# A change to a kernel

A Trainium2 kernel in raw Bass. Each change is traced through the code before it is run; then its result is given, and at the end why.

## The inputs

From the reference program:

~~~python
kernel_name = 'mk_macaron_d2_jaxref_r4_a1a2ec'
~~~

The reference program's inputs, by name, type and shape:

~~~text
L0_attn_x: float32 [8, 512, 256]
L0_attn_Wv: float32 [256, 256]
L0_attn_Wk: float32 [256, 256]
L0_attn_bk: float32 [256]
L0_attn_Wq: float32 [256, 256]
L0_attn_bq: float32 [256]
L0_attn_Wo: float32 [256, 256]
L0_ffn_w_gate: float32 [704, 256]
L0_ffn_w_up: float32 [704, 256]
L0_ffn_w_down: float32 [256, 704]
L1_attn_wq: float32 [256, 256]
L1_attn_aq: float32 [16, 256]
L1_attn_bq: float32 [256, 16]
L1_attn_wk: float32 [256, 256]
L1_attn_ak: float32 [16, 256]
L1_attn_bk: float32 [256, 16]
L1_attn_wv: float32 [256, 256]
L1_attn_av: float32 [16, 256]
L1_attn_bv: float32 [256, 16]
L1_attn_wo: float32 [256, 256]
L1_attn_ao: float32 [16, 256]
L1_attn_bo: float32 [256, 16]
L1_ffn_gamma_x: float32 [256]
L1_ffn_gamma_slot: float32 [256]
L1_ffn_slot_embeds: float32 [8, 128, 256]
L1_ffn_w1: float32 [256, 1024]
L1_ffn_w2: float32 [1024, 256]
~~~

## The kernel

This version passes the check below. Parts that the changes do not touch are left out, as marked.

~~~python
from contextlib import ExitStack
import numpy as np
import concourse.bass as bass
from concourse import mybir
B, T, D, P = 8, 512, 256, 128
NT = T // P
F, FC = 704, 6
FH = F // 2
NS, HID = 1024, 1024
NH, HD = 16, 16
DECAY = 0.99
BETA = DECAY ** P
C_ID, C_ROW, C_MASK, C_VB, C_NEG = 0, 128, 256, 384, 385
C_ALL = 513
DEBUG = []
LAB = ['']
def shape_constants():
    i = np.arange(P, dtype=np.float64)
    c = np.zeros((P, C_ALL), np.float64)
    c[:, C_ID:C_ID + P] = np.eye(P)
    c[:, C_ROW:C_ROW + P] = DECAY ** i[None, :]
    c[:, C_MASK:C_MASK + P] = np.where(i[:, None] <= i[None, :], DECAY ** (-i[:, None]), 0.0)
    c[:, C_VB] = DECAY * DECAY ** (P - 1 - i)
    c[:, C_NEG:C_NEG + P] = np.where(i[None, :] <= i[:, None], 0.0, -1e30)
    return c.astype(np.float32)
class Node:
    __slots__ = ("en", "fn", "deps", "sem", "by", "value", "cost", "end", "lab", "start")
    def __init__(self, en, fn, deps, sem, by, value=None):
        self.en, self.fn, self.deps, self.sem, self.by, self.value = en, fn, deps, sem, by, value
        self.lab = LAB[0]
class Cost:
    def __init__(self, en):
        self.en = en
    def each(self, out, rate):
        n = 1
        for d in out.shape[1:]:
            n *= d
        return n * rate
    def matmul(self, out, l, r, **kw):
        return self.each(out, 1.72 if l.dtype == mybir.dt.float32 else 0.43) + 3
    def transpose(self, out, src, ident):
        return 58
    def activation(self, out, *args, **kw):
        return 230 + self.each(out, 0.84)
    def vec(self, out, rate=1.05):
        if self.en == "pool":
            return 120 + self.each(out, 3.0)
        return 80 + self.each(out, rate)
    def tensor_copy(self, out, *args):
        return self.vec(out)
    def tensor_tensor(self, *args):
        return self.vec(args[0])
    def tensor_scalar(self, out, *args):
        return self.vec(out, 0.55)
    def scalar_tensor_tensor(self, out, *args):
        return self.vec(out)
    def tensor_reduce(self, out, src, *args, **kw):
        return self.vec(src)
    def reciprocal(self, out, *args):
        return self.vec(out)
    def bn_stats(self, out, src):
        return self.vec(src)
    def bn_aggr(self, out, src):
        return self.vec(src)
    def memset(self, out, *args):
        return self.vec(out)
    def dma_start(self, *args, **kw):
        return 600
ENGINES = ("pe", "act", "dve", "pool", "sp")
class Program:
    def __init__(self, nc, ctx):
        self.nc, self.ctx = nc, ctx
        self.sem = {n: ctx.enter_context(nc.semaphore("s_" + n)) for n in ENGINES}
        self.chains = {}
        self.dma_count = {}
        self.chain = None
    def on(self, chain):
        self.chain = self.chains.setdefault(chain, {n: [] for n in ENGINES})
    def op(self, en, fn, *deps, sig=True):
        n = Node(en, fn, flat(deps), en if sig else None, 1)
        self.chain[en].append(n)
        return n
    def dma(self, sem, fn, *deps):
        if sem not in self.sem:
            self.sem[sem] = self.ctx.enter_context(self.nc.semaphore("d_" + sem))
            self.dma_count[sem] = 0
        self.dma_count[sem] += 16
        n = Node("sp", fn, flat(deps), sem, 16, self.dma_count[sem])
        self.chain["sp"].append(n)
        return n
    def mark(self):
        out = []
        for n in ("pe", "act", "dve", "pool"):
            if self.chain[n]:
                last = self.chain[n][-1]
                last.sem = last.sem or n
                out.append(last)
        return out
    def merge(self, names):
        cost = {n: Cost(n) for n in ENGINES}
        at = {(c, n): 0 for c in names for n in ENGINES}
        free = {n: 0.0 for n in ENGINES}
        self.queue = {n: [] for n in ENGINES}
        for c in names:
            for n in ENGINES:
                for x in self.chains[c][n]:
                    x.end = None
        left = sum(len(self.chains[c][n]) for c in names for n in ENGINES)
        while left:
            best = None
            for rank, c in enumerate(names):
                for n in ENGINES:
                    q, i = self.chains[c][n], at[c, n]
                    if i >= len(q):
                        continue
                    start = free[n]
                    for d in q[i].deps:
                        if d.end is None:
                            start = None
                            break
                        if d.end > start:
                            start = d.end
                    if start is not None and (best is None or (start, rank) < best[0]):
                        best = ((start, rank), c, n, q[i])
            (start, _), c, n, x = best
            t = x.fn(cost[n]) if x.fn else 0
            free[n] = start + t
            x.start, x.cost = start, t
            x.end = start + t + (2000 if n == "sp" else 180 if n == "pe" else 100)
            self.queue[n].append(x)
            at[c, n] += 1
            left -= 1
        for n in ENGINES:
            v = 0
            for x in self.queue[n]:
                if x.sem == n:
                    v += 1
                    x.value = v
        return max(free.values())
    def play(self, en, eng):
        seen = {}
        for x in self.queue[en]:
# ... lines 143 to 149 left out
            if x.fn is not None:
                ins = x.fn(eng)
                if x.sem:
                    ins.then_inc(self.sem[x.sem], x.by)
def flat(x):
    if x is None:
        return []
    if isinstance(x, Node):
        return [x]
    return [t for y in x for t in flat(y)]
class Buf:
    def __init__(self, t):
        self.t = t
        self.rd = []
    def __getitem__(self, k):
        return self.t[k]
class Ring:
    def __init__(self, bufs):
        self.bufs, self.n = bufs, 0
    def take(self):
        b = self.bufs[self.n % len(self.bufs)]
        self.n += 1
        return b
def build(nc, a):
    f32, f32r, bf16, f16, u32 = (mybir.dt.float32, mybir.dt.float32r, mybir.dt.bfloat16,
                                 mybir.dt.float16, mybir.dt.uint32)
    ALU, ACT, AX = mybir.AluOpType, mybir.ActivationFunctionType, mybir.AxisListType.X
    ctx = ExitStack()
    with ctx:
        g = Program(nc, ctx)
        op, dma = g.op, g.dma
        def alloc(st, name, shape, dt):
            return Buf(st.enter_context(nc.sbuf_tensor(name, shape, dt)))
        def bc(ap, n):
            return ap.unsqueeze(len(ap.shape)).broadcast_to(list(ap.shape) + [n])
        cst = alloc(ctx, "cst", [P, C_ALL], f32)
        idb = alloc(ctx, "idb", [P, 2, P], bf16)
# ... lines 187 to 191 left out
        ident = cst[:, C_ID:C_ID + P]
        psum = ctx.enter_context(nc.psum_tensor("psum", [P, 8, 512], f32))
        def banks(lo, n, k):
            out = []
            for i in range(lo, lo + n, k):
                b = Buf(psum)
                b.i, b.k = i, k
                out.append(b)
            return Ring(out)
        def free_after(ring, *toks):
            for b in ring.bufs:
                b.rd = [[y.rd for y in z.bufs] if isinstance(z, Ring) else z for z in toks]
            return ring
        def pv(b):
            return psum[:, b.i:b.i + b.k, :].rearrange("p a n -> p (a n)")
        def layout_F0(st):
            return {"wgu": [alloc(st, f"wgu{s}", [P, 2, 2 * F], f32r) for s in "hl"],
                    "wd": [alloc(st, f"wd{s}", [P, FC, D], f32r) for s in "hl"]}
        def layout_F0_work(st, c, w):
            r = dict(w)
            r["xh"] = alloc(st, f"f0xh{c}", [P, 2, D], f32)
            r["xT"] = [alloc(st, f"f0xT{s}{c}", [P, 2, 2 * P], f32r) for s in "hl"]
            r["h"] = alloc(st, f"f0h{c}", [P, FC * P], f32)
            r["Y"] = alloc(st, f"f0Y{c}", [P, F], f32)
            r["M"] = alloc(st, f"f0M{c}", [P, F], f32)
            r["hT"] = [alloc(st, f"f0hT{s}{c}", [P, FC * P], f32r) for s in "hl"]
            r["sc"] = alloc(st, f"f0sc{c}", [P, 2, F // 16], f32)
            return r
        def layout_A0(st):
# ... lines 221 to 231 left out
            r["vf"] = Ring([alloc(st, f"a0vf{i}", [P, 2, D], f32) for i in range(2)])
            r["v"] = Ring([[alloc(st, f"a0v{s}{i}", [P, 2, D], f32r) for s in "hl"] for i in range(2)])
            r["af"] = Ring([alloc(st, f"a0af{i}", [P, P], f32) for i in range(2)])
            r["a"] = Ring([[alloc(st, f"a0a{s}{i}", [P, P], f32r) for s in "hl"] for i in range(2)])
            r["S"] = alloc(st, "a0S", [P, 2, D], f32)
            r["Sr"] = Ring([[alloc(st, f"a0S{s}{i}", [P, 2, D], f32r) for s in "hl"] for i in range(2)])
            r["yT"] = [alloc(st, f"a0yT{s}", [P, 2, T], f32r) for s in "hl"]
            return r
        def layout_A1(st):
            r = {}
            for n in ("q", "k", "v", "o"):
                r["w" + n] = [alloc(st, f"a1w{n}{s}", [P, 2, D], f32r) for s in "hl"]
            r["xh"] = alloc(st, "a1xh", [P, NT, D], f32)
            r["xT"] = [alloc(st, f"a1xT{s}", [P, 2, T], f32r) for s in "hl"]
            r["st"] = Ring([[alloc(st, f"a1st{s}{i}", [P, T], f16) for s in "hl"] for i in range(2)])
            r["Q"] = alloc(st, "a1Q", [P, 8, T], f16)
            r["K"] = alloc(st, "a1K", [P, 8, T], f16)
            flatv = alloc(st, "a1V", [P, NT * NH * 49], bf16)
            r["V"] = Buf(flatv[:, :].rearrange("p (t h n) -> p t h n", t=NT, h=NH))
            r["vw"] = flatv[:, 0:3072].bitcast(f32).rearrange("p (a n) -> p a n", a=3)
            r["P"] = Ring([alloc(st, f"a1P{i}", [P, T], f32) for i in range(3)])
            r["PT"] = Ring([alloc(st, f"a1PT{i}", [P, 2, T], f16) for i in range(2)])
            r["nm"] = Ring([alloc(st, f"a1nm{i}", [P, 1], f32) for i in range(6)])
            r["ri"] = Ring([alloc(st, f"a1ri{i}", [P, 8], f32) for i in range(2)])
            return r
        def layout_F1(st):
            r = {}
            r["se"] = [alloc(st, f"f1se{s}", [P, 2, NS], f16) for s in "hl"]
            r["w1"] = [alloc(st, f"f1w1{s}", [P, 2, HID], f16) for s in "hl"]
            r["w2"] = [alloc(st, f"f1w2{s}", [P, 8, D], f16) for s in "hl"]
            r["gx"] = Buf(cst[:, C_ROW:C_ROW + D])
            r["xn"] = [alloc(st, f"f1xn{s}", [P, NT, D], f16) for s in "hl"]
            r["xT"] = [alloc(st, f"f1xT{s}", [P, 2, T], f16) for s in "hl"]
            r["L"] = alloc(st, "f1L", [P, NT, NS], f32)
            r["e1"] = Ring([[alloc(st, f"f1e{s}{i}", [P, NT, 2 * P], f16) for s in "hl"] for i in range(2)])
            r["eT"] = [alloc(st, f"f1eT{s}", [P, 8, T], f16) for s in "hl"]
            r["d"] = Ring([alloc(st, f"f1d{i}", [P, 2, 512], f32) for i in range(2)])
            r["sl"] = [alloc(st, f"f1sl{s}", [P, 2, NS], f16) for s in "hl"]
            r["slrd"] = [None] * 4
            r["g"] = Ring([alloc(st, f"f1g{i}", [P, 2, 2 * P], f32) for i in range(2)])
            r["hT"] = [alloc(st, f"f1hT{s}", [P, 8, 2 * P], f16) for s in "hl"]
            r["pr"] = [alloc(st, f"f1pr{s}", [P, 8, D], f16) for s in "hl"]
            r["ms"] = alloc(st, "f1ms", [P, NT], f32)
            r["s2"] = Ring([alloc(st, f"f1s2{i}", [P, 2, NT], f32) for i in range(2)])
            r["mn"] = alloc(st, "f1mn", [P, 8], f32)
            r["s1"] = alloc(st, "f1s1", [P, 2, 8], f32)
            return r
        st1, st2, st3 = ExitStack(), ExitStack(), ExitStack()
        w0 = layout_F0(st1)
        FA = layout_F0_work(st1, "A", w0)
        FCW = layout_F0_work(st2, "C", w0)
# ... lines 283 to 285 left out
        A1 = layout_A1(st3)
        F1 = layout_F1(st3)
        def mm(out, l, r, start, stop):
            return lambda e: e.matmul(out, l, r, start=start, stop=stop)
        def group(out, terms, *deps, more=None):
            tok = None
            for n, (l, r) in enumerate(terms):
                last = n == len(terms) - 1
                tok = op("pe", mm(out, l, r, n == 0, last and more is None), *(deps if n == 0 else ()),
                         sig=last and more is None)
            if more is not None:
                tok = op("pe", mm(*more, False, True))
            return tok
        def three(lh, ll, rh, rl):
            return [(lh, rh), (lh, rl), (ll, rh)]
        def tr(out, src, *deps, sig=False):
            n = src.shape[0]
            return op("pe", lambda e: e.transpose(out, src, ident[:n, :n]), *deps, sig=sig)
        def split(src, hi, lo, *deps, scale=None, hi_en="act"):
            h32 = hi.bitcast(f32) if hi.dtype == f32r else hi
            if scale is None:
                th = (op("act", lambda e: e.activation(hi, src, ACT.Copy), *deps) if hi_en == "act" else
                      op(hi_en, lambda e: e.tensor_copy(hi, src), *deps))
                tl = op("dve", lambda e: e.tensor_tensor(lo, src, h32, ALU.subtract), th, *deps)
            else:
                th = op("act", lambda e: e.activation(hi, src, ACT.Copy, scale=scale), *deps)
                tl = op("dve", lambda e: e.scalar_tensor_tensor(lo, src, scale, h32, ALU.mult, ALU.subtract), th, *deps)
            return [th, tl]
        g.on("B")
        t_cst = dma("cst", lambda e: e.dma_start(cst[:, :], a["consts"]))
        x_d = a["L0_attn_x"].rearrange("b (t p) d -> p b t d", p=P)
        o_d = a["out"].rearrange("b (t p) d -> p b t d", p=P)
        xt = []
        for b in range(B):
            t = dma(f"x{b}", lambda e, b=b: e.dma_start(x[:, b, :, :], x_d[:, b, :, :]))
            xt.append([t] * NT)
        t_pw = [op("pool", lambda e: e.memset(pw[:, 0:4], -0.5)), op("pool", lambda e: e.memset(pw[:, 4:8], 0.5))]
        t_id1 = op("dve", lambda e: e.tensor_copy(idb[:, 0, :], cst[:, C_ID:C_ID + P]), t_cst)
        t_id2 = op("dve", lambda e: e.tensor_copy(idb[:, 1, :], cst[:, C_NEG:C_NEG + P]), t_cst)
        for c in "ABCD":
            g.on(c)
            op("pe", None, t_cst, sig=False)
        def layernorm(ch, b, xh, rms=False, tiles=range(NT)):
            st, mv, ve, rs = ln_small[ch]
            n = len(tiles)
            t_mv = []
            for i, t in enumerate(tiles):
                t1 = op("dve", lambda e, t=t, i=i: e.bn_stats(st[:, i, :], x[:, b, t, :]), xt[b][t], st.rd)
                t_mv.append(op("dve", lambda e, i=i: e.bn_aggr(mv[:, i, :], st[:, i, :]), t1, mv.rd))
            t2 = op("dve", lambda e: e.tensor_scalar(ve[:, 0, 0:n], mv[:, 0:n, 1], 1e-5, None, ALU.add), t_mv, ve.rd)
            t3 = op("pool", lambda e: e.tensor_tensor(rs[:, 0, 0:n], ve[:, 0, 0:n], pw[:, 0:n], ALU.pow), t2, t_pw, rs.rd)
            if rms:
                t4 = op("pool", lambda e: e.tensor_tensor(rs[:, 1, :], mv[:, :, 1], pw[:, 4:8], ALU.pow), t_mv, rs.rd)
                t5 = op("dve", lambda e: e.scalar_tensor_tensor(ve[:, 1, :], rs[:, 1, :], 16.0, rs[:, 0, :], ALU.mult, ALU.mult), t3, t4)
                t6 = op("dve", lambda e: e.tensor_scalar(ve[:, 1, :], ve[:, 1, :], 1e-12, None, ALU.max), t5)
                t7 = op("dve", lambda e: e.reciprocal(ve[:, 1, :], ve[:, 1, :]), t6)
                t3 = op("dve", lambda e: e.scalar_tensor_tensor(rs[:, 2, :], ve[:, 1, :], 16.0, rs[:, 0, :], ALU.mult, ALU.mult), t7)
            r = 2 if rms else 0
            out = []
            for i, t in enumerate(tiles):
                out.append(op("dve", lambda e, t=t, i=i: e.tensor_scalar(
                    xh[:, i, :], x[:, b, t, :], mv[:, i, 0:1], rs[:, r, i:i + 1], ALU.subtract, ALU.mult), t3, t_mv, xh.rd))
            st.rd, mv.rd, ve.rd, rs.rd = [t_mv, t2], [out, t3], [out, t3], [out]
            return out
        TIE = 1.0 - 2.0 ** -22
        def quant(src, dst, nb, Y, M, sc, *deps, mul_en="dve", n=P):
            s3 = src.rearrange("p (n k) -> p n k", k=16)
            d3 = dst.rearrange("p (n k) -> p n k", k=16)
            W = nb * 16
# ... lines 355 to 369 left out
        def ffn0_weights(R, ps, stage):
# ... lines 371 to 403 left out
            w0["ready"].extend(flat(toks))
        def ffn0(R, ch, ps, b, tp):
            xh, xT, h, hT, Y, M, sc = (R[k] for k in ("xh", "xT", "h", "hT", "Y", "M", "sc"))
            wg, wd = R["wgu"], R["wd"]
# ... lines 408 to 460 left out
        def attn0_weights(R, stage):
            toks = []
            for key, nm in (("q", "L0_attn_Wq"), ("k", "L0_attn_Wk"), ("v", "L0_attn_Wv"), ("o", "L0_attn_Wo")):
                st = stage.take()
                raw = st[:, :, 0:D]
                tl = dma("w" + key, lambda e, nm=nm, raw=raw: e.dma_start(raw, a[nm].rearrange("(k p) n -> p k n", p=P)), st.rd)
                st.rd = split(raw, R["w" + key][0][:, :, :], R["w" + key][1][:, :, :], tl)
                toks.append(st.rd)
            for i, nm in enumerate(("L0_attn_bq", "L0_attn_bk")):
                toks.append(dma("a0b", lambda e, i=i, nm=nm: e.dma_start(
                    R["bias"][:, i, :], a[nm].rearrange("(k p) -> p k", p=P), allow_slow_non_contiguous=True)))
            R["ready"] = toks
        def transposed(xh, xT, ps, t_xh, *deps):
            bk = ps.take()
            v = pv(bk)
            for k in range(2):
                for t in range(NT):
                    t_x = tr(v[:, k * T + t * P:k * T + (t + 1) * P], xh[:, t, k * P:(k + 1) * P], t_xh, bk.rd,
                             sig=k == 1 and t == NT - 1)
            xh.rd = [t_x]
            bk.rd = split(v.rearrange("p (k n) -> p k n", k=2), xT[0][:, :, :], xT[1][:, :, :], t_x, xT[0].rd, *deps)
            return bk.rd
        def proj_terms(W, xT, ns, ts_):
            out = []
            for k in range(2):
                out += three(W[0][:, k, ns], W[1][:, k, ns], xT[0][:, k, ts_], xT[1][:, k, ts_])
            return out
        def tok_terms(xT, W, ts_):
            out = []
            for k in range(2):
                out += three(xT[0][:, k, ts_], xT[1][:, k, ts_], W[0][:, k, :], W[1][:, k, :])
            return out
        def attn0(R, ch, ps, b):
# ... lines 494 to 520 left out
            S = R["S"]
# ... lines 522 to 597 left out
        WS = 64.0
        def ffn1_weights(R, ps, before):
            toks = []
            Lb = R["L"]
# ... lines 602 to 765 left out
        def ffn1_mlp(R, ps, b, t_sl, t_e2, s2, t_f):
# ... lines 767 to 801 left out
            for tp in range(2):
                bk = ps.take()
                v = pv(bk)
                for i in range(2):
                    ts_ = slice((2 * tp + i) * P, (2 * tp + i + 1) * P)
                    terms = []
                    for j in range(8):
                        terms += three(eT[0][:, j, ts_], eT[1][:, j, ts_], pr[0][:, j, :], pr[1][:, j, :])
                    to = group(v[:, i * D:(i + 1) * D], terms, t_e2, t_pr, bk.rd)
                for i in range(2):
                    t = 2 * tp + i
                    xt[b][t] = op("dve", lambda q, t=t, i=i, v=v: q.scalar_tensor_tensor(
                        x[:, b, t, :], v[:, i * D:(i + 1) * D], s2[:, 1, t:t + 1], x[:, b, t, :], ALU.mult, ALU.add), to, t_f)
                bk.rd = xt[b][2 * tp:2 * tp + 2]
            s2.rd = [xt[b]]
            eT[0].rd = [to]
            pr[0].rd = [to]
        def attn1_weights(R, ps, before):
            toks = []
            vw = R["vw"]
            for n, key in enumerate("qkvo"):
                w = R["P"].bufs[n % 3]
                w2 = w[:, :].rearrange("p (k d) -> p k d", k=2)
                bt = R["xh"][:, n, 0:32].rearrange("p (k r) -> p k r", k=2)
                at_ = vw[0:16, n % 3, :]
                tl = [dma("a1w" + key, lambda e, w2=w2, key=key: e.dma_start(w2, a["L1_attn_w" + key].rearrange("(k p) d -> p k d", p=P)), before, w.rd),
                      dma("a1w" + key, lambda e, bt=bt, key=key: e.dma_start(bt, a["L1_attn_b" + key].rearrange("(k p) r -> p k r", p=P)), before),
                      dma("a1w" + key, lambda e, at_=at_, key=key: e.dma_start(at_[:, 0:D], a["L1_attn_a" + key]), before, w.rd)]
                bk = ps.take()
                v = pv(bk)
                tb = []
                for k in range(2):
                    tb.append(tr(v[0:16, k * P:(k + 1) * P], bt[:, k, :], tl, bk.rd, sig=True))
                t1 = op("act", lambda e, v=v, at_=at_: e.activation(at_[:, D:2 * D], v[0:16, 0:D], ACT.Copy, scale=1.0 / 16.0), tb, before, w.rd)
                bk.rd = [t1]
                bk = ps.take()
                v = pv(bk)
                for k in range(2):
                    ks = slice(k * P, (k + 1) * P)
                    o = v[:, k * D:(k + 1) * D]
                    for m in range(2):
                        om = o[:, m * P:(m + 1) * P]
                        t = group(om, [(w2[:, m, ks], ident), (at_[:, ks], at_[:, D + m * P:D + (m + 1) * P])], tl, t1, bk.rd)
                w.rd = [t]
                W = R["w" + key]
                src = v.rearrange("p (k n) -> p k n", k=2)
                bk.rd = split(src, W[0][:, :, :], W[1][:, :, :], t, before)
                toks.append(bk.rd)
            t1 = op("dve", lambda e: e.memset(R["V"][:, :, :, 48:49], 1.0), before, toks)
            toks.append(t1)
            R["ready"] = toks
            R["xh"].rd = [toks]
            for pb in R["P"].bufs:
                pb.rd = [toks]
        def attn1(R, ch, pss, b):
            rdy = R["ready"]
            sring, tring, cring = pss
            xT, Q, K, V = R["xT"], R["Q"], R["K"], R["V"]
            t_xh = layernorm(ch, b, R["xh"])
            t_xT = []
            for k in range(2):
                bk = sring.take()
                v = pv(bk)
                for t in range(NT):
                    tt = tr(v[:, t * P:(t + 1) * P], R["xh"][:, t, k * P:(k + 1) * P], t_xh, bk.rd, sig=t == NT - 1)
                bk.rd = split(v, xT[0][:, k, :], xT[1][:, k, :], tt, xT[0].rd, rdy)
                t_xT.append(bk.rd)
            R["xh"].rd = [tt]
            t_qk = {}
            for c in range(2):
                for key, dst, kinds in (("q", Q, (0, 1, 0)), ("k", K, (0, 0, 1))):
                    bk = sring.take()
                    v = pv(bk)
                    tg = group(v, proj_terms(R["w" + key], xT, slice(c * P, (c + 1) * P), slice(0, T)), t_xT, bk.rd)
                    st = R["st"].take()
                    bk.rd = ts_ = split(v, st[0][:, :], st[1][:, :], tg, st[0].rd, scale=0.25 if key == "q" else None)
                    toks = []
                    for odd in range(2):
                        for part, kind in enumerate(kinds):
                            for j in range(4):
                                r = 32 * j + 16 * odd
                                o = 64 * odd + 16 * part
                                toks.append(dma(f"qk{key}{c}", lambda e, dst=dst, o=o, r=r, j=j, st=st, kind=kind, c=c: e.dma_start(
                                    dst[o:o + 16, 4 * c + j, :], st[kind][r:r + 16, :]), ts_, dst.rd))
                    st[0].rd = [toks[-1]]
                    t_qk[key, c] = toks[-1]
            t_V = []
            for t in range(NT):
                bk = sring.take()
                v = pv(bk)[:, 0:D]
                tg = group(v, tok_terms(xT, R["wv"], slice(t * P, (t + 1) * P)), t_xT, bk.rd)
                vf = R["P"].take()
                f1 = vf[:, 0:D].rearrange("p (h d) -> p h d", d=HD)
                v3 = v.rearrange("p (h d) -> p h d", d=HD)
                o = [V[:, t, :, 16 * i:16 * i + 16] for i in range(3)]
                t1 = op("act", lambda e, o=o, v3=v3: e.activation(o[0], v3, ACT.Copy), tg, V.rd)
                t2 = op("dve", lambda e, o=o, v3=v3, f1=f1: e.tensor_tensor(f1, v3, o[0], ALU.subtract), t1, vf.rd)
                bk.rd = [t1, t2]
                t3 = op("pool", lambda e, o=o, f1=f1: e.tensor_copy(o[1], f1), t2, V.rd)
                t4 = op("dve", lambda e, o=o, f1=f1: e.tensor_tensor(o[2], f1, o[1], ALU.subtract), t3, V.rd)
                vf.rd = [t4, t3]
                t_V.append([t1, t3, t4])
                xT[0].rd = [tg]
            ctxb = R["xh"]
            t_ctx = [[] for _ in range(NT)]
            work = [(t, h) for t in range(NT) for h in range(NH)]
            S, PTs, state = {}, {}, {}
            def scores(i):
                t, h = work[i]
                W = (t + 1) * P
                bk = sring.take()
                v = pv(bk)[:, 0:W]
                o = 64 * (h % 2)
                rows = slice(o, o + 48)
                q, k = Q[rows, h // 2, t * P:(t + 1) * P], K[rows, h // 2, 0:W]
                op("pe", mm(v, q, k, True, False), t_qk["q", h // 8], t_qk["k", h // 8], bk.rd, sig=False)
                tg = op("pe", mm(v[:, t * P:W], idb[:, 0, :], idb[:, 1, :], False, True), t_id1, t_id2)
                state["qk"] = tg
                nm = R["nm"].take()
                tm = op("dve", lambda e, nm=nm, v=v: e.tensor_reduce(nm[:, :], v, AX, ALU.max, negate=True), tg, nm.rd)
                pb = R["P"].take()
                te = op("act", lambda e, nm=nm, v=v, pb=pb, W=W: e.activation(pb[:, 0:W], v, ACT.Exp, bias=nm[:, 0:1]), tm, pb.rd)
                nm.rd = [te]
                bk.rd = [te]
                S[i] = (pb, te)
            def turn(i):
                t, h = work[i]
                W = (t + 1) * P
                pb, te = S.pop(i)
                bk = tring.take()
                v = pv(bk)
                for kb in range(t + 1):
                    tt = tr(v[:, kb * P:(kb + 1) * P], pb[:, kb * P:(kb + 1) * P], te, bk.rd, sig=kb == t)
                pb.rd = [tt]
                pt = R["PT"].take()
                bk.rd = split(v[:, 0:W], pt[:, 0, 0:W], pt[:, 1, 0:W], tt, pt.rd)
                PTs[i] = (pt, bk.rd)
            def values(i):
                t, h = work[i]
                pt, tp = PTs.pop(i)
                if h % 8 == 0:
                    state["c"] = cring.take()
                bk = state["c"]
                o = pv(bk)[:, (h % 8) * 49:(h % 8 + 1) * 49]
                terms = []
                for kb in range(t + 1):
                    ks = slice(kb * P, (kb + 1) * P)
                    terms += [(pt[:, 0, ks], V[:, kb, h, :]), (pt[:, 1, ks], V[:, kb, h, :])]
                tg = group(o, terms, tp, t_V, bk.rd)
                pt.rd = [tg]
                V.rd = [tg]
                if h % 8 == 7:
                    v = pv(bk)[:, 0:8 * 49].rearrange("p (h n) -> p h n", n=49)
                    ri = R["ri"].take()
                    cv = ctxb[:, t, (h // 8) * P:(h // 8 + 1) * P].rearrange("p (h d) -> p h d", d=HD)
                    t1 = op("dve", lambda e, ri=ri, v=v: e.reciprocal(ri[:, :], v[:, :, 48]), tg, ri.rd)
                    t2 = op("dve", lambda e, cv=cv, v=v: e.tensor_reduce(
                        cv, v[:, :, 0:48].rearrange("p h (s d) -> p h d s", s=3), AX, ALU.add), tg, ctxb.rd)
                    t3 = op("dve", lambda e, cv=cv, ri=ri: e.tensor_tensor(cv, cv, bc(ri[:, :], HD), ALU.mult), t1, t2)
                    bk.rd = [t1, t2]
                    ri.rd = [t3]
                    t_ctx[t].append(t3)
            N = len(work)
            for i in range(N + 2):
                if i < N:
                    scores(i)
                if 1 <= i <= N:
                    turn(i - 1)
                if i >= 2:
                    values(i - 2)
            Q.rd = K.rd = [state["qk"]]
            t_cT = []
            for k in range(2):
                bk = sring.take()
                v = pv(bk)
                for t in range(NT):
                    tt = tr(v[:, t * P:(t + 1) * P], ctxb[:, t, k * P:(k + 1) * P], t_ctx, bk.rd, sig=t == NT - 1)
                bk.rd = split(v, xT[0][:, k, :], xT[1][:, k, :], tt, xT[0].rd)
                t_cT.append(bk.rd)
            ctxb.rd = [tt]
            for t in range(NT):
                bk = sring.take()
                v = pv(bk)[:, 0:D]
                tg = group(v, tok_terms(xT, R["wo"], slice(t * P, (t + 1) * P)), t_cT, bk.rd)
                xt[b][t] = op("dve", lambda e, t=t, v=v: e.tensor_tensor(x[:, b, t, :], v, x[:, b, t, :], ALU.add), tg)
                bk.rd = [xt[b][t]]
            xT[0].rd = [tg]
        w0["ready"] = []
        for c, R in (("A", FA), ("C", FCW)):
            g.on(c)
            R["hz"] = op("dve", lambda e, h=R["h"]: e.memset(h[:, F:FC * P], 0.0))
        psA, psC, psB = banks(0, 2, 1), banks(2, 2, 1), banks(4, 4, 2)
        st0 = Ring([Buf(A0["xh"][:, :, :].rearrange("p (a t) d -> p a (t d)", a=2)), Buf(A0["kf"].t)])
        g.on("A")
        LAB[0] = "f0w"
        ffn0_weights(FA, psA, st0)
        g.on("B")
        LAB[0] = "a0w"
        attn0_weights(A0, st0)
        A0["xh"].rd, A0["kf"].rd = st0.bufs[0].rd, st0.bufs[1].rd
        LAB[0] = "ffn0a"
        for b in range(B):
            for tp in range(2):
# ... lines 1005 to 1009 left out
        LAB[0] = "attn0"
        for b in range(B):
            attn0(A0, "B", psB, b)
        m_B = g.mark()
        psA = free_after(banks(0, 3, 1), psA, psC, m_C)
        ps1, ps2 = free_after(banks(3, 3, 1), m_B, m_C), free_after(banks(6, 2, 1), m_B)
        LAB[0] = "f1w"
        ffn1_weights(F1, ps1, [m_B, m_C])
        g.on("A")
        LAB[0] = "ffn0b"
# ... lines 1020 to 1022 left out
        m_A = g.mark()
        def ffn1(b, ps1, ps2):
            g.on("B")
            LAB[0] = "f1s"
            r = ffn1_slots(F1, ps1, b)
            g.on("D")
            LAB[0] = "f1m"
            ffn1_mlp(F1, ps2, b, *r)
        for b in range(B):
            ffn1(b, ps1, ps2)
        g.on("B")
        m_B = g.mark()
        g.on("A")
        LAB[0] = "a1w"
        attn1_weights(A1, psA, m_A)
        m_A = g.mark()
        LAB[0] = "attn1"
        psA = (free_after(banks(0, 2, 1), m_A), free_after(banks(2, 1, 1), m_A), free_after(banks(3, 1, 1), m_A, m_B))
        ps1 = free_after(banks(4, 2, 1), m_B)
        for b in range(B):
            g.on("A")
            LAB[0] = "attn1"
            attn1(A1, "A", psA, b)
            ffn1(b, ps1, ps2)
            g.on("out")
            dma("out", lambda e, b=b: e.dma_start(o_d[:, b, :, :], x[:, b, :, :]), xt[b])
        g.on("out")
        g.chain["sp"].append(Node("sp", None, [g.chain["sp"][-1]], None, 0))
        EST = g.merge(("D", "B", "A", "C", "out"))
        if DEBUG:
            DEBUG[0](g, EST)
        block = ctx.enter_context(nc.Block())
        @block.sync
        def _(e):
            g.play("sp", e)
        @block.gpsimd
        def _(e):
            g.play("pool", e)
        @block.scalar
        def _(e):
            g.play("act", e)
        @block.vector
        def _(e):
            g.play("dve", e)
        @block.tensor
        def _(e):
            g.play("pe", e)
        ctx.callback(st3.close)
def kernel(**inputs):
# ... lines 1072 to 1077 left out
    for name, v in host.items():
        arrays[f"in_{name}"] = v
        aps[name] = nc.dram_tensor(f"in_{name}", v.shape, mybir.dt.from_np(v.dtype), kind="ExternalInput").ap()
    aps["out"] = nc.dram_tensor("out_0", (B, T, D), mybir.dt.float32, kind="ExternalOutput").ap()
# ... lines 1082 to 1085 left out
~~~

## The check

Each version is built for the chip and then run in the instruction-level simulator with its race detector on. The run must end, and the outputs must be finite and agree with the reference within bounds. A version can fail by a data race, a semaphore race, a deadlock, NaN or inf, wrong values, a read of memory that it has not written, or a refusal by the build. The simulator fills memory that was never written with NaN and refuses most reads of bytes that still belong to an earlier tile.

## Change 1, to the kernel above

~~~diff
--- before.py
+++ after.py
@@ -9,6 +9,7 @@
 NS, HID = 1024, 1024
 NH, HD = 16, 16
 DECAY = 0.99
+MAXROW = 4096.0
 BETA = DECAY ** P
 C_ID, C_ROW, C_MASK, C_VB, C_NEG = 0, 128, 256, 384, 385
 C_ALL = 513
@@ -246,13 +247,15 @@
             r["st"] = Ring([[alloc(st, f"a1st{s}{i}", [P, T], f16) for s in "hl"] for i in range(2)])
             r["Q"] = alloc(st, "a1Q", [P, 8, T], f16)
             r["K"] = alloc(st, "a1K", [P, 8, T], f16)
-            flatv = alloc(st, "a1V", [P, NT * NH * 49], bf16)
-            r["V"] = Buf(flatv[:, :].rearrange("p (t h n) -> p t h n", t=NT, h=NH))
-            r["vw"] = flatv[:, 0:3072].bitcast(f32).rearrange("p (a n) -> p a n", a=3)
-            r["P"] = Ring([alloc(st, f"a1P{i}", [P, T], f32) for i in range(3)])
-            r["PT"] = Ring([alloc(st, f"a1PT{i}", [P, 2, T], f16) for i in range(2)])
-            r["nm"] = Ring([alloc(st, f"a1nm{i}", [P, 1], f32) for i in range(6)])
-            r["ri"] = Ring([alloc(st, f"a1ri{i}", [P, 8], f32) for i in range(2)])
+            r["V"] = alloc(st, "a1V", [P, NT, NH, HD + 1], f32)
+            r["PT"] = Ring([alloc(st, f"a1PT{i}", [P, T], f32) for i in range(3)])
+            r["nm"] = Ring([alloc(st, f"a1nm{i}", [P, NH], f32) for i in range(2)])
+            r["mh"] = alloc(st, "a1mh", [P, NH], f16)
+            r["mt"] = alloc(st, "a1mt", [P, 2, 2, 8], f32)
+            r["mr"] = Ring([alloc(st, f"a1mr{i}", [32, P], f16) for i in range(2)])
+            r["ri"] = alloc(st, "a1ri", [P, NH], f32)
+            r["c"] = alloc(st, "a1c", [P, D], f32)
+            r["cT"] = Ring([[alloc(st, f"a1cT{s}{i}", [P, 2, P], f32r) for s in "hl"] for i in range(2)])
             return r
         def layout_F1(st):
             r = {}
@@ -322,7 +325,7 @@
         t_pw = [op("pool", lambda e: e.memset(pw[:, 0:4], -0.5)), op("pool", lambda e: e.memset(pw[:, 4:8], 0.5))]
         t_id1 = op("dve", lambda e: e.tensor_copy(idb[:, 0, :], cst[:, C_ID:C_ID + P]), t_cst)
         t_id2 = op("dve", lambda e: e.tensor_copy(idb[:, 1, :], cst[:, C_NEG:C_NEG + P]), t_cst)
-        for c in "ABCD":
+        for c in "ABCDE":
             g.on(c)
             op("pe", None, t_cst, sig=False)
         def layernorm(ch, b, xh, rms=False, tiles=range(NT)):
@@ -818,49 +821,53 @@
             pr[0].rd = [to]
         def attn1_weights(R, ps, before):
             toks = []
-            vw = R["vw"]
+            ones = [op("dve", lambda e: e.memset(R["V"][:, :, :, HD:HD + 1], 1.0), before),
+                    op("dve", lambda e: e.memset(R["K"][32:64, :, :], MAXROW), before),
+                    op("dve", lambda e: e.memset(R["K"][96:128, :, :], MAXROW), before)]
+            vw = R["Q"][0:16, :, :].rearrange("p j n -> p (j n)").bitcast(f32).rearrange("p (i n) -> p i n", i=4)
             for n, key in enumerate("qkvo"):
-                w = R["P"].bufs[n % 3]
+                w = R["PT"].take()
                 w2 = w[:, :].rearrange("p (k d) -> p k d", k=2)
                 bt = R["xh"][:, n, 0:32].rearrange("p (k r) -> p k r", k=2)
-                at_ = vw[0:16, n % 3, :]
+                at_ = vw[:, n, :]
                 tl = [dma("a1w" + key, lambda e, w2=w2, key=key: e.dma_start(w2, a["L1_attn_w" + key].rearrange("(k p) d -> p k d", p=P)), before, w.rd),
                       dma("a1w" + key, lambda e, bt=bt, key=key: e.dma_start(bt, a["L1_attn_b" + key].rearrange("(k p) r -> p k r", p=P)), before),
-                      dma("a1w" + key, lambda e, at_=at_, key=key: e.dma_start(at_[:, 0:D], a["L1_attn_a" + key]), before, w.rd)]
+                      dma("a1w" + key, lambda e, at_=at_, key=key: e.dma_start(at_[:, 0:D], a["L1_attn_a" + key]), before)]
                 bk = ps.take()
                 v = pv(bk)
                 tb = []
                 for k in range(2):
                     tb.append(tr(v[0:16, k * P:(k + 1) * P], bt[:, k, :], tl, bk.rd, sig=True))
-                t1 = op("act", lambda e, v=v, at_=at_: e.activation(at_[:, D:2 * D], v[0:16, 0:D], ACT.Copy, scale=1.0 / 16.0), tb, before, w.rd)
+                t1 = op("act", lambda e, v=v, at_=at_: e.activation(at_[:, D:2 * D], v[0:16, 0:D], ACT.Copy, scale=1.0 / 16.0), tb, before)
                 bk.rd = [t1]
                 bk = ps.take()
                 v = pv(bk)
+                def cols(ap, key=key):
+                    return ap.rearrange("p (j o r) -> p o r j", j=4, o=2) if key in "qk" else ap
                 for k in range(2):
                     ks = slice(k * P, (k + 1) * P)
-                    o = v[:, k * D:(k + 1) * D]
                     for m in range(2):
-                        om = o[:, m * P:(m + 1) * P]
-                        t = group(om, [(w2[:, m, ks], ident), (at_[:, ks], at_[:, D + m * P:D + (m + 1) * P])], tl, t1, bk.rd)
+                        om = v[:, k * D + m * P:k * D + (m + 1) * P]
+                        if key in "qk":
+                            om = om.rearrange("p (o r j) -> p o r j", o=2, j=4)
+                        t = group(om, [(w2[:, m, ks], cols(ident)), (at_[:, ks], cols(at_[:, D + m * P:D + (m + 1) * P]))], tl, t1, bk.rd)
                 w.rd = [t]
                 W = R["w" + key]
-                src = v.rearrange("p (k n) -> p k n", k=2)
-                bk.rd = split(src, W[0][:, :, :], W[1][:, :, :], t, before)
+                bk.rd = split(v.rearrange("p (k n) -> p k n", k=2), W[0][:, :, :], W[1][:, :, :], t, before)
                 toks.append(bk.rd)
-            t1 = op("dve", lambda e: e.memset(R["V"][:, :, :, 48:49], 1.0), before, toks)
-            toks.append(t1)
-            R["ready"] = toks
+            R["ready"] = [toks, ones]
             R["xh"].rd = [toks]
-            for pb in R["P"].bufs:
+            R["Q"].rd = [toks]
+            R["K"].rd = [ones]
+            for pb in R["PT"].bufs:
                 pb.rd = [toks]
-        def attn1(R, ch, pss, b):
+        def attn1_scores(R, ch, ps, b):
             rdy = R["ready"]
-            sring, tring, cring = pss
             xT, Q, K, V = R["xT"], R["Q"], R["K"], R["V"]
             t_xh = layernorm(ch, b, R["xh"])
             t_xT = []
             for k in range(2):
-                bk = sring.take()
+                bk = ps.take()
                 v = pv(bk)
                 for t in range(NT):
                     tt = tr(v[:, t * P:(t + 1) * P], R["xh"][:, t, k * P:(k + 1) * P], t_xh, bk.rd, sig=t == NT - 1)
@@ -870,7 +877,7 @@
             t_qk = {}
             for c in range(2):
                 for key, dst, kinds in (("q", Q, (0, 1, 0)), ("k", K, (0, 0, 1))):
-                    bk = sring.take()
+                    bk = ps.take()
                     v = pv(bk)
                     tg = group(v, proj_terms(R["w" + key], xT, slice(c * P, (c + 1) * P), slice(0, T)), t_xT, bk.rd)
                     st = R["st"].take()
@@ -878,114 +885,126 @@
                     toks = []
                     for odd in range(2):
                         for part, kind in enumerate(kinds):
-                            for j in range(4):
-                                r = 32 * j + 16 * odd
-                                o = 64 * odd + 16 * part
-                                toks.append(dma(f"qk{key}{c}", lambda e, dst=dst, o=o, r=r, j=j, st=st, kind=kind, c=c: e.dma_start(
-                                    dst[o:o + 16, 4 * c + j, :], st[kind][r:r + 16, :]), ts_, dst.rd))
+                            o = 64 * odd + 16 * part
+                            src = st[kind][64 * odd:64 * odd + 64, :]
+                            toks.append(dma(f"qk{key}{c}", lambda e, dst=dst, o=o, src=src, c=c: e.dma_start(
+                                dst[o:o + 16, 4 * c:4 * c + 4, :], src), ts_, dst.rd))
                     st[0].rd = [toks[-1]]
                     t_qk[key, c] = toks[-1]
             t_V = []
             for t in range(NT):
-                bk = sring.take()
+                bk = ps.take()
                 v = pv(bk)[:, 0:D]
                 tg = group(v, tok_terms(xT, R["wv"], slice(t * P, (t + 1) * P)), t_xT, bk.rd)
-                vf = R["P"].take()
-                f1 = vf[:, 0:D].rearrange("p (h d) -> p h d", d=HD)
-                v3 = v.rearrange("p (h d) -> p h d", d=HD)
-                o = [V[:, t, :, 16 * i:16 * i + 16] for i in range(3)]
-                t1 = op("act", lambda e, o=o, v3=v3: e.activation(o[0], v3, ACT.Copy), tg, V.rd)
-                t2 = op("dve", lambda e, o=o, v3=v3, f1=f1: e.tensor_tensor(f1, v3, o[0], ALU.subtract), t1, vf.rd)
-                bk.rd = [t1, t2]
-                t3 = op("pool", lambda e, o=o, f1=f1: e.tensor_copy(o[1], f1), t2, V.rd)
-                t4 = op("dve", lambda e, o=o, f1=f1: e.tensor_tensor(o[2], f1, o[1], ALU.subtract), t3, V.rd)
-                vf.rd = [t4, t3]
-                t_V.append([t1, t3, t4])
-                xT[0].rd = [tg]
-            ctxb = R["xh"]
-            t_ctx = [[] for _ in range(NT)]
-            work = [(t, h) for t in range(NT) for h in range(NH)]
-            S, PTs, state = {}, {}, {}
-            def scores(i):
-                t, h = work[i]
+                t1 = op("act", lambda e, t=t, v=v: e.activation(
+                    V[:, t, :, 0:HD], v.rearrange("p (h d) -> p h d", d=HD), ACT.Copy), tg, V.rd)
+                bk.rd = [t1]
+                t_V.append(t1)
+            xT[0].rd = [tg]
+            t_mx = []
+            mh, mt = R["mh"], R["mt"]
+            for t in range(NT):
                 W = (t + 1) * P
-                bk = sring.take()
-                v = pv(bk)[:, 0:W]
-                o = 64 * (h % 2)
-                rows = slice(o, o + 48)
-                q, k = Q[rows, h // 2, t * P:(t + 1) * P], K[rows, h // 2, 0:W]
-                op("pe", mm(v, q, k, True, False), t_qk["q", h // 8], t_qk["k", h // 8], bk.rd, sig=False)
-                tg = op("pe", mm(v[:, t * P:W], idb[:, 0, :], idb[:, 1, :], False, True), t_id1, t_id2)
-                state["qk"] = tg
+                G = T // W
                 nm = R["nm"].take()
-                tm = op("dve", lambda e, nm=nm, v=v: e.tensor_reduce(nm[:, :], v, AX, ALU.max, negate=True), tg, nm.rd)
-                pb = R["P"].take()
-                te = op("act", lambda e, nm=nm, v=v, pb=pb, W=W: e.activation(pb[:, 0:W], v, ACT.Exp, bias=nm[:, 0:1]), tm, pb.rd)
-                nm.rd = [te]
-                bk.rd = [te]
-                S[i] = (pb, te)
-            def turn(i):
-                t, h = work[i]
+                t_m = []
+                for h0 in range(0, NH, G):
+                    bk = ps.take()
+                    v = pv(bk)
+                    n = min(G, NH - h0)
+                    for i in range(n):
+                        h = h0 + i
+                        rows = slice(64 * (h % 2), 64 * (h % 2) + 48)
+                        s = v[:, i * W:(i + 1) * W]
+                        q, k = Q[rows, h // 2, t * P:(t + 1) * P], K[rows, h // 2, 0:W]
+                        op("pe", mm(s, q, k, True, False), t_qk["q", h // 8], t_qk["k", h // 8], bk.rd, sig=False)
+                        tg = op("pe", mm(s[:, t * P:W], idb[:, 0, :], idb[:, 1, :], False, True), t_id1, t_id2, sig=i == n - 1)
+                    tm = op("dve", lambda e, nm=nm, v=v, n=n, W=W, h0=h0: e.tensor_reduce(
+                        nm[:, h0:h0 + n], v[:, 0:n * W].rearrange("p (i k) -> p i k", i=n), AX, ALU.max, negate=True), tg, nm.rd)
+                    bk.rd = [tm]
+                    t_m.append(tm)
+                t1 = op("dve", lambda e, nm=nm: e.tensor_scalar(mh[:, :], nm[:, :], 1.0 / MAXROW, None, ALU.mult), t_m, mh.rd)
+                by = lambda ap: ap.rearrange("p (j o) -> p o j", o=2)
+                t2 = op("dve", lambda e, by=by: e.tensor_copy(mt[:, :, 0, :], by(mh[:, :])), t1, mt.rd)
+                t3 = op("dve", lambda e, by=by, nm=nm: e.scalar_tensor_tensor(
+                    mt[:, :, 1, :], by(nm[:, :]), 1.0 / MAXROW, by(mh[:, :]), ALU.mult, ALU.subtract), t1, mt.rd)
+                mh.rd, nm.rd = [t2, t3], [t1, t3]
+                bk = ps.take()
+                v = pv(bk)
+                t4 = tr(v[0:32, 0:P], mt[:, :, :, :].rearrange("p o q j -> p (o q j)"), t2, t3, bk.rd, sig=True)
+                mt.rd = [t4]
+                mr = R["mr"].take()
+                t5 = op("act", lambda e, mr=mr, v=v: e.activation(mr[:, :], v[0:32, 0:P], ACT.Copy), t4, mr.rd)
+                bk.rd = [t5]
+                toks = []
+                for odd in range(2):
+                    for part in range(2):
+                        r, o = 8 * (2 * odd + part), 64 * odd + 48 + part
+                        toks.append(dma(f"mx{t}", lambda e, o=o, r=r, t=t, mr=mr: e.dma_start(
+                            Q[o:o + 1, :, t * P:(t + 1) * P], mr[r:r + 8, :]), t5, Q.rd))
+                mr.rd = [toks[-1]]
+                t_mx.append(toks[-1])
+            return t_qk, t_mx, t_V, tg
+        def attn1_values(R, ps, cring, b, t_qk, t_mx, t_V, t_s):
+            Q, K, V = R["Q"], R["K"], R["V"]
+            for t in range(NT):
                 W = (t + 1) * P
-                pb, te = S.pop(i)
-                bk = tring.take()
+                G = T // W
+                cb = cring.take()
+                cv = pv(cb)[:, 0:NH * (HD + 1)].rearrange("p (h n) -> p h n", h=NH)
+                qs = slice(t * P, (t + 1) * P)
+                groups = [list(range(h0, min(h0 + G, NH))) for h0 in range(0, NH, G)]
+                held = {}
+                def probs(hs, t=t, W=W, qs=qs):
+                    bk = ps.take()
+                    v = pv(bk)
+                    for i, h in enumerate(hs):
+                        rows = slice(64 * (h % 2), 64 * (h % 2) + 50)
+                        for kb in range(t + 1):
+                            s = v[:, i * W + kb * P:i * W + (kb + 1) * P]
+                            last = i == len(hs) - 1 and kb == t
+                            tg = op("pe", mm(s, K[rows, h // 2, kb * P:(kb + 1) * P], Q[rows, h // 2, qs], True, kb < t),
+                                    t_qk["q", h // 8], t_qk["k", h // 8], t_mx[t], bk.rd, sig=False)
+                            if kb == t:
+                                tg = op("pe", mm(s, idb[:, 1, :], idb[:, 0, :], False, True), t_id1, t_id2, sig=last)
+                    pt = R["PT"].take()
+                    te = op("act", lambda e, n=len(hs) * W: e.activation(pt[:, 0:n], v[:, 0:n], ACT.Exp), tg, pt.rd)
+                    bk.rd = [te]
+                    held[hs[0]] = (pt, te)
+                    return tg
+                def values(hs, t=t, W=W, cv=cv, cb=cb):
+                    pt, te = held.pop(hs[0])
+                    for i, h in enumerate(hs):
+                        terms = [(pt[:, i * W + kb * P:i * W + (kb + 1) * P], V[:, kb, h, :]) for kb in range(t + 1)]
+                        tg = group(cv[:, h, :], terms, te, t_V, cb.rd)
+                    pt.rd = [tg]
+                    return tg
+                for i in range(len(groups) + 1):
+                    if i < len(groups):
+                        t_p = probs(groups[i])
+                    if i > 0:
+                        tg = values(groups[i - 1])
+                ri, c = R["ri"], R["c"]
+                t1 = op("dve", lambda e, cv=cv: e.reciprocal(ri[:, :], cv[:, :, HD]), tg, ri.rd)
+                t2 = op("dve", lambda e, cv=cv: e.tensor_tensor(
+                    c[:, :].rearrange("p (h d) -> p h d", d=HD), cv[:, :, 0:HD], bc(ri[:, :], HD), ALU.mult), t1, c.rd)
+                cb.rd, ri.rd = [t1, t2], [t2]
+                bk = ps.take()
                 v = pv(bk)
-                for kb in range(t + 1):
-                    tt = tr(v[:, kb * P:(kb + 1) * P], pb[:, kb * P:(kb + 1) * P], te, bk.rd, sig=kb == t)
-                pb.rd = [tt]
-                pt = R["PT"].take()
-                bk.rd = split(v[:, 0:W], pt[:, 0, 0:W], pt[:, 1, 0:W], tt, pt.rd)
-                PTs[i] = (pt, bk.rd)
-            def values(i):
-                t, h = work[i]
-                pt, tp = PTs.pop(i)
-                if h % 8 == 0:
-                    state["c"] = cring.take()
-                bk = state["c"]
-                o = pv(bk)[:, (h % 8) * 49:(h % 8 + 1) * 49]
-                terms = []
-                for kb in range(t + 1):
-                    ks = slice(kb * P, (kb + 1) * P)
-                    terms += [(pt[:, 0, ks], V[:, kb, h, :]), (pt[:, 1, ks], V[:, kb, h, :])]
-                tg = group(o, terms, tp, t_V, bk.rd)
-                pt.rd = [tg]
-                V.rd = [tg]
-                if h % 8 == 7:
-                    v = pv(bk)[:, 0:8 * 49].rearrange("p (h n) -> p h n", n=49)
-                    ri = R["ri"].take()
-                    cv = ctxb[:, t, (h // 8) * P:(h // 8 + 1) * P].rearrange("p (h d) -> p h d", d=HD)
-                    t1 = op("dve", lambda e, ri=ri, v=v: e.reciprocal(ri[:, :], v[:, :, 48]), tg, ri.rd)
-                    t2 = op("dve", lambda e, cv=cv, v=v: e.tensor_reduce(
-                        cv, v[:, :, 0:48].rearrange("p h (s d) -> p h d s", s=3), AX, ALU.add), tg, ctxb.rd)
-                    t3 = op("dve", lambda e, cv=cv, ri=ri: e.tensor_tensor(cv, cv, bc(ri[:, :], HD), ALU.mult), t1, t2)
-                    bk.rd = [t1, t2]
-                    ri.rd = [t3]
-                    t_ctx[t].append(t3)
-            N = len(work)
-            for i in range(N + 2):
-                if i < N:
-                    scores(i)
-                if 1 <= i <= N:
-                    turn(i - 1)
-                if i >= 2:
-                    values(i - 2)
-            Q.rd = K.rd = [state["qk"]]
-            t_cT = []
-            for k in range(2):
-                bk = sring.take()
-                v = pv(bk)
-                for t in range(NT):
-                    tt = tr(v[:, t * P:(t + 1) * P], ctxb[:, t, k * P:(k + 1) * P], t_ctx, bk.rd, sig=t == NT - 1)
-                bk.rd = split(v, xT[0][:, k, :], xT[1][:, k, :], tt, xT[0].rd)
-                t_cT.append(bk.rd)
-            ctxb.rd = [tt]
-            for t in range(NT):
-                bk = sring.take()
+                for k in range(2):
+                    tt = tr(v[:, k * P:(k + 1) * P], c[:, k * P:(k + 1) * P], t2, bk.rd, sig=k == 1)
+                c.rd = [tt]
+                cT = R["cT"].take()
+                bk.rd = split(v[:, 0:D].rearrange("p (k n) -> p k n", k=2), cT[0][:, :, :], cT[1][:, :, :], tt, cT[0].rd)
+                t_cT = bk.rd
+                bk = ps.take()
                 v = pv(bk)[:, 0:D]
-                tg = group(v, tok_terms(xT, R["wo"], slice(t * P, (t + 1) * P)), t_cT, bk.rd)
-                xt[b][t] = op("dve", lambda e, t=t, v=v: e.tensor_tensor(x[:, b, t, :], v, x[:, b, t, :], ALU.add), tg)
+                to = group(v, tok_terms(cT, R["wo"], slice(0, P)), t_cT, bk.rd)
+                cT[0].rd = [to]
+                xt[b][t] = op("dve", lambda e, t=t, v=v: e.tensor_tensor(x[:, b, t, :], v, x[:, b, t, :], ALU.add), to)
                 bk.rd = [xt[b][t]]
-            xT[0].rd = [tg]
+            Q.rd = K.rd = [t_p, tg, t_s]
+            V.rd = [tg]
         w0["ready"] = []
         for c, R in (("A", FA), ("C", FCW)):
             g.on(c)
@@ -1037,18 +1056,23 @@
         attn1_weights(A1, psA, m_A)
         m_A = g.mark()
         LAB[0] = "attn1"
-        psA = (free_after(banks(0, 2, 1), m_A), free_after(banks(2, 1, 1), m_A), free_after(banks(3, 1, 1), m_A, m_B))
+        psA = free_after(banks(0, 1, 1), m_A)
+        psE = free_after(banks(1, 2, 1), m_A)
+        psV = free_after(banks(3, 1, 1), m_A, m_B)
         ps1 = free_after(banks(4, 2, 1), m_B)
         for b in range(B):
             g.on("A")
-            LAB[0] = "attn1"
-            attn1(A1, "A", psA, b)
+            LAB[0] = "a1s"
+            r = attn1_scores(A1, "A", psA, b)
+            g.on("E")
+            LAB[0] = "a1v"
+            attn1_values(A1, psE, psV, b, *r)
             ffn1(b, ps1, ps2)
             g.on("out")
             dma("out", lambda e, b=b: e.dma_start(o_d[:, b, :, :], x[:, b, :, :]), xt[b])
         g.on("out")
         g.chain["sp"].append(Node("sp", None, [g.chain["sp"][-1]], None, 0))
-        EST = g.merge(("D", "B", "A", "C", "out"))
+        EST = g.merge(("D", "B", "E", "A", "C", "out"))
         if DEBUG:
             DEBUG[0](g, EST)
         block = ctx.enter_context(nc.Block())
~~~

### Trace

1. Hunks in order.
- `MAXROW = 4096.0`: new constant.
- `layout_A1`: `V` becomes f32 [P,4,16,17]; `PT` a ring of three f32 [P,512]; `P` and `vw` go; `nm`, `mh`, `mt`, `mr`, `ri`, `c`, `cT` are new or reshaped.
- Chain "E" gets the `t_cst` wait on PE.
- `attn1_weights`: memsets of `V[..., 16]`, `K[32:64]`, `K[96:128]`; `vw` aliases `Q[0:16]`; q/k columns permuted by `cols`.
- `attn1_scores`: six DMAs per `qk` semaphore instead of 24; G heads share a bank; row maxima go through `mh`, `mt`, `mr` into `Q` rows 48, 49, 112, 113 on semaphores `mx{t}`.
- `attn1_values`: transposed scores over 50 rows, Exp, f32 value matmuls, output projection.
- Banks: `psA` 0, `psE` 1 and 2, `psV` 3; merge order gains "E".

2. Space, bytes per partition. Removed: V 6272, P 6144, PT 4096, nm 24, ri 64, total 16600. Added: V 4352, PT 6144, nm 128, mh 32, mt 128, mr 512, ri 64, c 1024, cT 4096, total 16480. By tensor sizes alone the layout shrinks by 120 bytes.

3. Is every read row of `K` and `Q` written? `probs` reads rows 0:50 and 64:114. In `K` the DMAs write 0:48 and 64:112, and the memsets write 32:64 and 96:128. The overlap on 32:48 is ordered by `R["K"].rd = [ones]`, the `dst.rd` of the first DMAs. In `Q` rows 48, 49 (odd 0) and 112, 113 (odd 1) come from the `mx{t}` DMAs for columns of tile t, and `probs` waits on `t_mx[t]`. All read rows have a writer.

4. Can the `Q` DMAs overwrite `vw` early? `vw` is 8·512 f16, that is 2048 f32, four slices of 512, one per key, so the dropped `w.rd` wait protected a reuse that no longer exists. `R["Q"].rd = [toks]` holds the projection DMAs until all four splits are done. `R["PT"].take()` gives slots 0, 1, 2, 0; key "o" reloads slot 0 behind `w.rd = [t]` from key "q".

5. Permutation. `cols` streams source column j·32+o·16+r in order (o, r, j), so output column o·64+r·4+j holds head 2j+o, dimension r. The DMA source `st[kind][64*odd:64*odd+64, :]` is 64×512 in order (r, j, n), and the destination `dst[o:o+16, 4c:4c+4, :]` is 16×4×512 in the same order. `mt` flattens as o·16+q·8+j, and `r = 8*(2*odd+part)` gives 0, 8, 16, 24, which match. The term −max/4096, times the 4096 in `K`, restores −max. The indices agree. `dma_start` is given source and destination of different shape ([64,512] against [16,4,512], and [8,128] against [1,8,128]); whether the builder accepts that is not shown.

6. DMA semaphores. `qkq0` gains 96 per batch and consumers wait on `toks[-1]`, the full count. The next batch's DMAs on it wait on `Q.rd = [t_p, tg, t_s]`, which follow the consumers. `mx{t}` gains 64 per batch under the same `Q.rd`. `mr` slot 0 is reused at t=2 behind `mr.rd = [toks[-1]]` of t=0. No wait can be met by a later batch's increments. How `play` emits the waits is left out.

7. Row-maximum loop, run by hand. t=0: W=128, G=4, h0 = 0, 4, 8, 12. t=1: W=256, G=2. t=2: W=384, G=1. t=3: W=512, G=1. For t=0, h0=0 the PE queue of chain A holds:
- i=0: `mm(s, q, k, True, False)` with rows 0:48, output bank 0 columns 0:128; then the mask matmul `mm(s[:, t*P:W], idb[:,0,:], idb[:,1,:], False, True)` over 128 rows, `sig` false.
- i=1: h=1, rows 64:112, output bank 0 columns 128:256, waiting only on `t_qk` and `bk.rd`; then its mask matmul.
- i=2 (rows 0:48) and i=3 (rows 64:112) follow, with `sig` only on the last mask matmul.

8. Do the written-bits survive? Each head's start clears the bank's bits after the previous head's mask matmul has been issued, and the Trainium skill, "PSUM — Partial Sum Buffer", states that matmuls start and complete in program order and that a start clears bits, not data. Each group closes before the next opens, so accumulation is right.

9. Do the row tiles collide? Head 0 uses 48 rows from partition 0 and head 1 uses 48 rows from partition 64. The Trainium skill, "TensorE: Matmul & The Clock Gate", says the row tile follows the operands' start partition and that matmuls on distinct row groups run concurrently. The PSUM page cited in step 8 adds that different row tiles may not access one bank at once, that software must synchronise them, and that such writes raised the collision error. The passing version gave each head its own `sring.take()`, with `bk.rd` waiting on the Exp of the previous user, so two row tiles never shared a bank without a semaphore between. Now heads 0 and 1 write bank 0, all four quadrants, with no semaphore: `sig=False` on the first matmul and `sig=i == n - 1` on the mask matmul. The only instruction between them is the full-array mask matmul. It carries no wait, and program order fixes only start and finish order, not exclusion. The access is unsynchronised for t=0 and t=1 of every batch.

10. The same pattern in `probs`. For t=0, `groups[0]` is heads 0 to 3: rows 0:50 into bank 1 columns 0:128, mask matmul, rows 64:114 into columns 128:256. For t=1, head 0 writes columns 0:256 and head 1 writes 256:512 of one bank. Only `sig=last` signals. For t=2 and t=3 a bank holds one head and `bk.rd = [te]` separates users.

11. Remaining places. `values` writes `cv[:, h, :]`, 17 columns at offset 17h, ending at 272, behind `te`, `t_V` and `cb.rd`; both operands are f32 and span 128 rows. `pt.rd` is set one group late, but with three slots `probs(i+3)` is traced after `values(i)`. `V` rewrites wait on `V.rd = [tg]`. Bank 0 is always drained by one engine at a time (in `split`, `tl` waits on `th`), and `bk.rd` makes the next writer wait. `psE` banks 1 and 2 were last used by `attn1_weights`, covered by `m_A`. `t2` reads one PSUM tensor, `cv`. `scalar_tensor_tensor` into `mt` reads `nm` and `mh`, both from partition 0. The next batch's layernorm reads `x[:, b+1]` through `xt`, and chain A's waits on chain E point only to earlier batches, so no cycle forms.

12. Weighing. Indices, initialisation, semaphore counts and ring reuse close on quoted lines. The shape mismatch of step 5 would be met first, at build, but nothing printed shows a refusal. The fault that follows from the printed lines is step 9: writes from row tiles 0 and 64 into bank 0 with no semaphore between, present in the instruction stream of every batch from t=0, repeated in step 10. The intervening mask matmul leaves a chance that it is not flagged. The forecast is a PSUM bank conflict, reported as a data race in batch 0 of `attn1_scores`.

Verdict before the run: it fails with a data race (chance of passing: 33 in 100).

### Result

The version failed with a data race.

~~~text
PsumBankConflict: PSUM bank conflict (core 0): PE WRITE(psum) and the earlier PE WRITE(psum) both use PSUM bank 0, partitions 0-31, and nothing orders them: the earlier instruction is PE instruction #10381 and engine PE is only synchronized with PE instructions through #10380. PSUM collision: two Tensor Engine matmuls from different row tiles (stationary operands at SBUF partitions 0 and 64, tiling mode 64x128) write the same PSUM bank quadrant (partitions 0-127 and 0-127) without ordering. The PE array runs different row tiles of one tiling mode concurrently; on trn2 this is NRT error 1004 (PSUM_COLLISION) at 4 or more fp32 columns per matmul and silently wrong sums at 1-2 columns.
Prior Instruction I-26035 :  PE Matmult wait:S[s_act]>=1069 out=[dt.float32@psum_set:[[4096, 128], [1, 128]]] in=[dt.float16@a1K_set:[[4096, 48], [1, 128]], dt.float16@a1Q_set:[[4096, 48], [1, 128]]] start_tensor_calc=True stop_tensor_calc=False tile_size=(64, 128) tile_position=(0, 0) 
Current Instruction I-26037 :  PE Matmult out=[dt.float32@psum_set+128:[[4096, 128], [1, 128]]] in=[dt.float16@a1K_set+262144:[[4096, 48], [1, 128]], dt.float16@a1Q_set+262144:[[4096, 48], [1, 128]]] start_tensor_calc=True stop_tensor_calc=False tile_size=(64, 128) tile_position=(64, 0) 
~~~

## Trying a fix

Step 9 found this fault: in `attn1_scores` at t=0, heads 0 and 1 write bank 0 from row tiles 0 and 64 of mode 64x128, PE #10381 (I-26035) and I-26037. Step 10's `probs` shares it. Grouping heads by parity keeps one row tile per bank between semaphore waits; `by` must follow.

~~~diff
--- before.py
+++ after.py
@@ -914,5 +914,5 @@
                     n = min(G, NH - h0)
                     for i in range(n):
-                        h = h0 + i
+                        h = 2 * ((h0 + i) % 8) + (h0 + i) // 8
                         rows = slice(64 * (h % 2), 64 * (h % 2) + 48)
                         s = v[:, i * W:(i + 1) * W]
@@ -925,5 +925,5 @@
                     t_m.append(tm)
                 t1 = op("dve", lambda e, nm=nm: e.tensor_scalar(mh[:, :], nm[:, :], 1.0 / MAXROW, None, ALU.mult), t_m, mh.rd)
-                by = lambda ap: ap.rearrange("p (j o) -> p o j", o=2)
+                by = lambda ap: ap.rearrange("p (o j) -> p o j", o=2)
                 t2 = op("dve", lambda e, by=by: e.tensor_copy(mt[:, :, 0, :], by(mh[:, :])), t1, mt.rd)
                 t3 = op("dve", lambda e, by=by, nm=nm: e.scalar_tensor_tensor(
@@ -954,5 +954,5 @@
                 cv = pv(cb)[:, 0:NH * (HD + 1)].rearrange("p (h n) -> p h n", h=NH)
                 qs = slice(t * P, (t + 1) * P)
-                groups = [list(range(h0, min(h0 + G, NH))) for h0 in range(0, NH, G)]
+                groups = [[2 * j + odd for j in range(j0, j0 + G)] for odd in range(2) for j0 in range(0, NH // 2, G)]
                 held = {}
                 def probs(hs, t=t, W=W, qs=qs):
~~~

G is 4, 2, 1, 1 and divides the eight heads of each parity, so every bank holds one row tile until `tm` or `te` has drained it, and `bk.rd` orders the change of tile. Slots of `nm` now run parity first, which the new `by` passes to `mt` unchanged. No count or space changes. The remaining risk is a later fault in the `mx` DMAs, the transposed scores or the values, none of which the run is shown to have reached. Chance of passing: 82 in 100.

The patched version passed the check.

The run confirms that the build and the race detector accept parity-ordered groups and that the outputs agree with the reference; the patched version was not run on a chip. The patch cures the fault: at t=0 and t=1 four or two heads still share a bank, and their score matmuls are all of one row tile. The mask matmuls between them use all 128 rows, which is another tiling mode, and the race detector accepts them in the same bank without a wait. The patch also reorders the heads at t=2 and t=3, where a bank already held one head and the fault was absent. The `groups` hunk was not tested alone.

## Why change 1 failed

The rule that decides the case comes from the Trainium skill, "PSUM — Partial Sum Buffer": different row tiles must not access one PSUM bank at the same time, and software has to synchronise them. Before the change each head took its own bank with `sring.take()`, and `bk.rd` made the bank's next writer wait for the Exp that read it.

On a chip, that page and the message give error 1004 for such writes at four or more fp32 columns when they overlap. Whether the mask matmul prevents the overlap is not run.

The trace in hindsight. Step 9 decided it, and step 8, which also holds, could not save it: start and finish order protects the written-bits but does not keep two row tiles out of one bank. The result settles step 5's doubt: the build accepted the DMAs of differing shape, since the simulator ran. It also settles step 12's doubt: the mask matmul between the two writes does not count as ordering for the checker. The second site, `probs` in step 10, was never reported; the patched version orders its heads by parity as well. Step 6 rested on the left-out wait lines of `play`, and the pass bears out its conclusion for the patched version.

To carry over. When a change packs several matmul outputs into one PSUM bank, list the start partition and the number of rows of each matmul's operands. Outputs from different row tiles of one tiling mode that write the same quadrant of a bank need a semaphore wait or an explicit drain between them, or separate banks; queue order on TensorE is not enough.
